# A change to a kernel

A Trainium2 kernel in Tile for eight cores. Each change is traced through the code before it is run; then its result is given, and at the end why.

## The inputs

From the reference program:

~~~python
kernel_name = 'mk_conv_preact_d2_conv_nhwc768_r2_c73782'
~~~

The reference program's inputs, by name, type and shape, before any split over the cores:

~~~text
x: bfloat16 [2, 48, 48, 384]
L0_conv_registers: bfloat16 [16, 384]
L0_conv_qkv_w: bfloat16 [1152, 384]
L0_conv_qkv_b: bfloat16 [1152]
L0_conv_out_w: bfloat16 [384, 384]
L0_conv_out_b: bfloat16 [384]
L1_conv_qkv_w: bfloat16 [1152, 384]
L1_conv_qkv_b: bfloat16 [1152]
L1_conv_proj_w: bfloat16 [384, 384]
L1_conv_proj_b: bfloat16 [384]
L1_conv_rel_pos_h: bfloat16 [63, 32]
L1_conv_rel_pos_w: bfloat16 [63, 32]
~~~

## The kernel

This version passes the check below. Parts that the changes do not touch are left out, as marked.

~~~python
import contextlib
import numpy as np
import ml_dtypes
from concourse import bass, mybir
BF = mybir.dt.bfloat16
F32 = mybir.dt.float32
I32 = mybir.dt.int32
ALU = mybir.AluOpType
AF = mybir.ActivationFunctionType
AX = mybir.AxisListType
C = 384
NH = 12
TOK = 576
NTOK = 2304
BR, BC = 4, 16
NBLK = 9
NK = 236
KT = 118
SCALE = float(1.0 / np.sqrt(32.0))
def input_shard_spec():
    return {}
def _onehot_np():
    pat = np.zeros((2, 64, 18, 16, 8), np.float32)
    for tt in range(18):
        e = (tt % 6) % 2
        for i in range(15):
            pat[:, 32 + i, tt, i, :] = 1.0
        for jj in range(8):
            pat[:, 47 + 8 * e + jj, tt, :, jj] = 1.0
        pat[:, 63, tt] = 1.0
    return pat.reshape(128, NTOK).astype(ml_dtypes.bfloat16)
def _select_np():
    sel = np.zeros((128, 4, 9, 64), np.float32)
    for j in range(4):
        a_, b_, d = [32 * ((j + n) % 4) for n in (1, 2, 3)]
        def add(k, base, hi, col, val):
            if k < 47:
                sel[(base + k) if k < 32 else (d + hi + k - 32), j, g, col] += val
        for g in range(9):
# ... lines 40 to 42 left out
            for i in range(15):
                add(16 * a + i, a_, 2, 32 + i, 1.0)
                add(16 * a + 15, a_, 2, 32 + i, -1.0)
            for jj in range(16):
                add(16 * bp + jj, b_, 17, 47 + jj, 1.0)
                add(16 * a + 15, a_, 2, 47 + jj, 1.0)
            sel[d, j, g, 63] = 1.0
    return sel.reshape(128, 4 * 9 * 64).astype(ml_dtypes.bfloat16)
def _blocks():
    out = []
    for rb in range(3):
        for cb in range(3):
            out.append((4 * rb, 16 * cb, 4 * rb, min(max(16 * cb - 3, 0), 26)))
    return out
def _mask_np():
    m = np.zeros((4, KT, NBLK, 2, 64), np.float32)
    for c in range(4):
        for bi, (qr, qc, kr, kc) in enumerate(_blocks()):
            q = np.arange(64)
            qh, qw = 12 * c + qr + q // 16, qc + q % 16
# ... lines 63 to 68 left out
            )
            ok[kk >= 110] = True
            m[c, :, bi] = ok.reshape(2, KT, 64).transpose(1, 0, 2)
    return m.reshape(4 * KT, NBLK * 128).astype(ml_dtypes.bfloat16)
def _group_np():
    ch = np.arange(C).reshape(3, 128).T
    g = (ch[:, :, None] // 12 == np.arange(32)).astype(np.float32)
    gt = np.zeros((128, C), np.float32)
    gt[:32] = np.arange(C)[None, :] // 12 == np.arange(32)[:, None]
    bm = (np.arange(128)[:, None] // 32 == np.arange(4)).astype(np.float32)
    return np.ascontiguousarray(np.concatenate([g.reshape(128, 96) / 12.0, gt, bm], 1))
def _blockones_np():
    p = np.arange(128) // 32
    same = p[:, None] == p[None, :]
    turned = (p[:, None] + 3) % 4 == p[None, :]
    return np.concatenate([np.eye(128), same, turned], 1).astype(ml_dtypes.bfloat16)
HEADROOM = 70.0
TINY = 1e-35
LOST = 1e-30
PAIRS = [(0, 1), (2, 3), (4, 5), (6, 7), (8, 9), (10, 11)]
ALLC = [list(range(8))]
def kernel(tc, ins, outs):
    nc = tc.nc
    consts = {
        "onehot": nc.inline_tensor(_onehot_np(), name="c_onehot"),
        "select": nc.inline_tensor(_select_np(), name="c_select"),
        "mask": nc.inline_tensor(_mask_np(), name="c_mask"),
        "group": nc.inline_tensor(_group_np(), name="c_group"),
        "ident": nc.inline_tensor(_blockones_np(), name="c_ident"),
    }
    pid = nc.partition_id()
    with tc.sbuf_pool(name="flags", bufs=1) as fp:
        bad = fp.tile([1, 1], I32, name="bad")
        _forward(tc, ins, outs, consts, pid, bad, False)
        flag = nc.values_load(bad[:], min_val=0, max_val=128)
        with tc.If(flag > 0):
            _forward(tc, ins, outs, consts, pid, None, True)
def _forward(tc, ins, outs, consts, pid, bad, slow):
    nc = tc.nc
    blocks = _blocks()
    xf = ins["x"][:, :, :, :].rearrange("b h w c -> (b h w) c")
    of = outs[0][:, :, :, :].rearrange("b h w c -> (b h w) c")
    with contextlib.ExitStack() as st:
        E = mybir.EngineType
        per = st.enter_context(tc.sbuf_pool(name="per", bufs=1))
# ... lines 114 to 116 left out
        ps0 = l0.enter_context(tc.tile_pool(name="ps0", bufs=2, space=bass.MemoryType.PSUM))
        pools = {"p": ps0}
        def ps_s2():
            return ps0.tile([128, 1024], F32, name="T", tag="T")
        def ps_m():
            return pools["p"].tile([128, 512], F32, name="M", tag="M", bufs=4 if pools["p"] is ps0 else 2)
        idb = per.tile([128, 384], BF, name="idb")
        nc.sync.dma_start(out=idb[:], in_=consts["ident"][:, :])
        ident = idb[:, 0:128]
        bones = idb[:, 128:256]
        turned = idb[:, 256:384]
        every = [per.tile([128, 8, TOK], BF, name=f"every{i}") for i in range(3)]
        scr = [e[:].rearrange("p a c -> p (a c)") for e in every]
        kaug = [per.tile([128, NTOK], BF, name=f"kaug{h}") for h in range(6)]
        def stage(h):
            return kaug[h][:].rearrange("p (t c) -> p t c", t=6)
        xin = stage(1)[0:96]
        w0raw, w1raw = [stage(5), stage(4)], [stage(3), stage(2)]
        xh0 = p0.tile([72, 2, C], BF, name="xh0")
        xh1 = p0.tile([72, 2, C], BF, name="xh1")
# ... lines 137 to 147 left out
        def load_raw(eng, qkv, out, raw):
            src = ins[qkv][:, :].rearrange("(t p) c -> p t c", p=128)
            eng.dma_start(out=raw[0][:, 0:3, :], in_=src[:, 0:3, :])
            eng.dma_start(out=raw[0][:, 3:6, :], in_=src[:, 3:6, :])
            eng.dma_start(out=raw[1][:, 0:3, :], in_=src[:, 6:9, :])
            eng.dma_start(out=raw[1][:, 3:6, :], in_=ins[out][:, :].rearrange("(t p) c -> p t c", p=128))
        load_raw(nc.sync, "L0_conv_qkv_w", "L0_conv_out_w", w0raw)
        gall = per.tile([128, 484], F32, name="gall")
        nc.sync.dma_start(out=gall[:], in_=consts["group"][:, :])
        regs = p0.tile([16, C], BF, name="regs")
        nc.sync.dma_start(out=regs[:], in_=ins["L0_conv_registers"][:, :])
        braw = p0.tile([24, 128], BF, name="braw")
# ... lines 160 to 164 left out
        mask = p0.tile([KT, NBLK, 128], BF, name="mask")
# ... lines 166 to 168 left out
        rph = p0.tile([63, 2, 4, 32], BF, name="rph")
# ... lines 170 to 172 left out
        ab = per.tile([128, 60, 128], BF, name="ab")
        ones = per.tile([1, 128], BF, name="ones")
        onesf = p0.tile([128, 128], F32, name="onesf")
        v0 = p0.tile([KT, 2 * NBLK, NH, 33], BF, name="v0")
        vs = p0.tile([128, 7, NH, 33], BF, name="vs")
        dv = l0.enter_context(tc.tile_pool(name="dv", bufs=1, space=bass.MemoryType.DRAM))
        vd = [dv.tile([n, NH * 33], BF, name=f"vd{i}") for i, n in enumerate((480, 672))]
# ... lines 180 to 183 left out
        xraw = p0.tile([128, 3, 864], BF, name="xraw")
# ... lines 185 to 191 left out
        for kt in range(3):
# ... lines 193 to 195 left out
        for kt in range(3):
# ... lines 197 to 200 left out
        def pack_stats(bs, pool, tag, ncol):
            mv = pool.tile([128, 3, 2], F32, name="mv" + tag)
            pay = pool.tile([128, ncol], F32, name="pay" + tag)
            p3 = pay[:, 0:6].rearrange("p (a b) -> p a b", b=2)
            for kt in range(3):
                nc.vector.bn_aggr(mv[:, kt, :], bs[:, kt, :, :].rearrange("p a b -> p (a b)"))
            nc.vector.tensor_tensor(p3[:, :, 1], mv[:, :, 0], mv[:, :, 0], ALU.mult)
            nc.vector.tensor_copy(p3[:, :, 0], mv[:, :, 0])
            nc.vector.tensor_tensor(p3[:, :, 1], p3[:, :, 1], mv[:, :, 1], ALU.add)
            return pay
        half = per.tile([128, 2], F32, name="half")
        nc.gpsimd.memset(half[:], 0.5)
        def root(v):
            nc.gpsimd.tensor_tensor(v, v, half[:, 0 : v.shape[1]], ALU.pow)
        eps_t = {}
        for e in (1e-5, 1e-30):
            eps_t[e] = per.tile([128, 1], F32, name=f"eps{len(eps_t)}")
            nc.vector.memset(eps_t[e][:], e)
        def group_norm(allst, pool, tag, eps, times_r, busy=None):
            tot = pool.tile([128, 6], F32, name="tot" + tag)
# ... lines 221 to 229 left out
            g32 = pool.tile([32, 2], F32, name="g32" + tag)
            nc.vector.tensor_scalar(g32[:], g[0:32, 0:2], 0.25, None, ALU.mult)
            m, e2 = g32[:, 0:1], g32[:, 1:2]
            v = pool.tile([32, 2], F32, name="var" + tag)
# ... lines 234 to 241 left out
            hl = pool.tile([32, 2, 2], BF, name="hl" + tag)
# ... lines 243 to 251 left out
            gs = pool.tile([128, 3, 2], F32, name="gs" + tag)
# ... lines 253 to 256 left out
        gtb = per.tile([32, C], BF, name="gtb")
        nc.gpsimd.tensor_copy(gtb[:], gall[0:32, 96:480])
        tab = per.tile([128, 1], F32, name="tab")
        nc.scalar.activation(tab[:], eps_t[1e-5][:], AF.Sqrt)
        st0 = per.tile([128, 8, 6], F32, name="st0")
        st1 = per.tile([128, 8, 7], F32, name="st1")
        bs0 = p0.tile([128, 3, 2, 6], F32, name="bs0")
        for kt in range(3):
# ... lines 265 to 267 left out
        with tc.collective(replica_groups=ALLC, shared_outs=[st0[:]], sems=1) as cc:
            inc = cc.remote_dma_broadcast_einops(
                st0[:], pay0[:], remote_sem=cc.sems[0], repeat="R p f -> S p R f"
            )
            cc.wait_inc(cc.sems[0], inc, acquire=[st0[:]])
        for kt in range(3):
            nc.scalar.copy(xraw[:, kt, :], sxb[kt][:, 0:864])
        def load_wt(raw, dst, engs, kts=range(3)):
            for kt in kts:
                s = ps_s2()
# ... lines 278 to 287 left out
        w0 = p0.tile([128, 3, 1536], BF, name="w0")
        load_wt(w0raw, w0, [nc.vector.tensor_copy, nc.scalar.copy, None], (0, 1))
        bias = per.tile([128, 24], F32, name="bias")
        bcol = per.tile([128, 24], BF, name="bcol")
# ... lines 292 to 296 left out
        xn = p0.tile([128, 3, 880], BF, name="xn")
        m = ps_m()
        mb = m[:].bitcast(BF)
        for kt in range(3):
            nc.tensor.transpose(mb[:, 16 * kt : 16 * kt + 16], regs[:, kt * 128 : kt * 128 + 128], ident[:16, :16])
        nc.vector.tensor_copy(xn[:, :, 864:880], mb[:, 0:48].rearrange("p (a b) -> p a b", a=3))
        def bias_row(w, bv, bo, name):
# ... lines 304 to 312 left out
            row = per.tile([1, C], BF, name=name)
# ... lines 314 to 318 left out
        for kt in range(3):
# ... lines 320 to 322 left out
        kall = p0.tile([128, 3, 880], BF, name="kall")
        qall = p0.tile([128, 3, TOK], BF, name="qall")
        amx = p0.tile([128, 2, 3], F32, name="amx")
        def gather(dst, src, bi, eng):
            _, _, kr, kc = blocks[bi]
            d = dst[:].rearrange("p k (t x) -> p k t x", t=2)
            for kt in range(3):
                s = src[:, kt, 0:864].rearrange("p (r c) -> p r c", c=48)[:, kr : kr + 10, kc : kc + 22]
                eng.tensor_copy(
                    d[:, kt, :, 0:110].rearrange("p t (r c) -> p t r c", c=22),
                    s.rearrange("p (t r) c -> p t r c", t=2),
                )
            eng.tensor_copy(d[:, :, :, 110:118], src[:, :, 864:880].rearrange("p k (t x) -> p k t x", t=2))
# ... lines 336 to 354 left out
        def v_load(bi):
            _, _, kr, kc = blocks[bi]
            for t in range(2):
                d = vd[min(kr, 1)][0:1]
                tok = (kr + 5 * t - 4 * min(kr, 1)) * 48 + kc
                src = bass.AP(d.tensor, d.offset + tok * 396, [[48 * 396, 5], [396, 22], [1, 396]])
                nc.sync.dma_start(out=v0[0:110, 2 * bi + t].rearrange("p h e -> p (h e)"), in_=src)
        for hg in range(3):
# ... lines 363 to 365 left out
            if hg == 1:
                vr = p0.tile([16, NH, 33], BF, name="vr")
# ... lines 368 to 417 left out
        prod = p0.tile([128, 3, 4], F32, name="prod")
# ... lines 419 to 427 left out
        shift0 = p0.tile([128, 1], F32, name="shift0")
        nc.vector.tensor_reduce(shift0[:], m[:, 0:12], AX.X, ALU.min)
        nc.vector.tensor_scalar(shift0[:], shift0[:], HEADROOM, None, ALU.add)
        min0 = per.tile([128, 5], F32, name="min0")
        nc.vector.memset(min0[:], 1.0)
        xk = per.tile([128, 3, 18, 128], BF, name="xk")
        x1 = per.tile([128, 3, TOK + 2], BF, name="x1")
        xsend = p0.tile([128, 3, TOK], BF, name="xsend")
        kblks = {}
        for bi in range(NBLK):
            kblks[bi] = r0.tile([128, 3, NK], BF, name="kblk", tag="kblk", bufs=NBLK)
# ... lines 439 to 443 left out
        def load_onehot(h):
            g = gate[0]
            nc.vector.tensor_copy(kaug[h][0:1, 0:1], g[0:1, 0, 0:1])
            nc.sync.dma_start(out=kaug[h][:], in_=consts["onehot"][:, :])
        sel = per.tile([128, 4, 9, 64], BF, name="sel")
        def load_sel():
            nc.vector.tensor_copy(sel[0:1, 0, 0, 0:1], gate[0][0:1, 0, 0:1])
            nc.sync.dma_start(out=sel[:], in_=consts["select"][:, :].rearrange("p (a b c) -> p a b c", a=4, b=9))
        def q_of(j, hg, bi):
            qr, qc, _, _ = blocks[bi]
            q = qall[32 * j : 32 * j + 32, hg, :].rearrange("p (r c) -> p r c", c=48)
            return q[:, qr : qr + 4, qc : qc + 16]
        def l0_scores(bi, kblk):
            ps = []
            for jj in range(2):
# ... lines 459 to 471 left out
                p = r0.tile([KT, 2, 384], BF, name="p0t", tag="p0t", bufs=6)
# ... lines 473 to 475 left out
        def l0_mask(bi, p):
            pv = p[:].rearrange("p a (h b) -> p (a h) b", b=128)
            nc.vector.tensor_tensor(pv, pv, mask[:, bi, :].unsqueeze(1).to_broadcast([KT, 6, 128]), ALU.mult)
        def l0_scores_slow(bi, kblk):
# ... lines 480 to 483 left out
            neg = r0.tile([64, NK], F32, name="negs", bufs=1)
# ... lines 485 to 489 left out
            ps = [r0.tile([KT, 2, 384], BF, name="p0t", tag="p0t", bufs=6) for _ in range(2)]
            for hg in range(3):
                for j in range(4):
                    qc = r0.tile([128, 64], BF, name="qcs", bufs=2)
                    P = slice(32 * j, 32 * j + 32)
# ... lines 495 to 497 left out
                    sm = r0.tile([64, NK], F32, name="sms", bufs=2)
                    nc.vector.tensor_tensor(sm[:], m[0:64, 0:NK], neg[:], ALU.add)
                    mx = r0.tile([64, 1], F32, name="mxs", bufs=2)
                    nc.vector.tensor_reduce(mx[:], sm[:], AX.X, ALU.max)
                    nc.vector.tensor_scalar(sm[:], sm[:], mx[:], None, ALU.subtract)
                    e = r0.tile([64, NK], BF, name="es", bufs=2)
# ... lines 504 to 510 left out
        def l0_pv(o, b2, bi, ps):
            for h in range(NH):
                hg, j = h // 4, h % 4
                for t in range(2):
                    nc.tensor.matmul(
                        o[64 * b2 : 64 * b2 + 64, 33 * h : 33 * h + 33],
                        ps[j // 2][:, j % 2, (hg * 2 + t) * 64 : (hg * 2 + t + 1) * 64],
                        v0[:, 2 * bi + t, h, :],
                        start=t == 0,
                        stop=t == 1,
                    )
        def l0_norm(o, ip, n):
            ov = o[:n, 0 : 33 * NH].rearrange("p (h e) -> p h e", e=33)
            rc = r0.tile([128, NH], F32, name="rc0")
# ... lines 525 to 528 left out
            on = r0.tile([128, C], BF, name="on0")
# ... lines 530 to 536 left out
        def l0_turn(n, on):
            m = ps_m()
            mb = m[:].bitcast(BF)
            for kt in range(3):
                nc.tensor.transpose(mb[:, kt * 128 : kt * 128 + n], on[:n, kt * 128 : kt * 128 + 128], ident[:n, :n])
            return mb
        def l0_ot(n, mb):
            ot_ = r0.tile([128, 3, 128], BF, name="oT0")
            nc.vector.tensor_copy(ot_[:, :, 0:n], mb[:, 0:384].rearrange("p (a b) -> p a b", a=3)[:, :, 0:n])
            return ot_
        def l0_proj(n, ot_):
            m = ps_m()
            for ot in range(3):
                for kt in range(3):
                    nc.tensor.matmul(
                        m[:, ot * 128 : ot * 128 + n],
                        w0[:, kt, 1152 + ot * 128 : 1280 + ot * 128],
                        ot_[:, kt, 0:n],
                        start=kt == 0,
                        stop=kt == 2,
                    )
            return m
        def l0_add(bis, m):
            for b2, bi in enumerate(bis):
                qr, qc, _, _ = blocks[bi]
                def blk(ap):
                    return ap.rearrange("p k (r c) -> p k r c", c=48)[:, :, qr : qr + 4, qc : qc + 16]
                a = m[:, 0:384].rearrange("p (k n) -> p k n", k=3)[:, :, 64 * b2 : 64 * b2 + 64]
                nc.vector.tensor_tensor(
                    blk(x1[:, :, 0:TOK]), a.rearrange("p k (r c) -> p k r c", c=16), blk(xraw[:, :, 144:720]), ALU.add
                )
        w1 = per.tile([128, 3, 1536], BF, name="w1")
        ext = per.tile([128, 2, 96], BF, name="ext")
        rev = per.tile([128, 2, 64], BF, name="rev")
        exh = per.tile([128, 60], BF, name="exh")
        relb = per.tile([128, 2], F32, name="relb")
        def l1_consts_a():
            load_wt(w1raw, w1, [nc.scalar.copy] * 3)
            load_onehot(2)
            load_onehot(3)
# ... lines 577 to 591 left out
        def l1_consts_b():
            rq = p0.tile([128, 2, 64], BF, name="rq")
            nc.vector.tensor_tensor(rq[:, :, 0:63], rev[:, :, 0:63], rev[:, :, 0:63], ALU.mult)
            m = ps_m()
            for n in range(2):
                nc.tensor.matmul(m[:, 64 * n : 64 * n + 63], bones, rq[:, n, 0:63], start=True, stop=True)
            nc.vector.tensor_reduce(
                relb[:], m[:, 0:128].rearrange("p (a b) -> p a b", a=2)[:, :, 0:63], AX.X, ALU.max
            )
            nc.vector.tensor_scalar(relb[:], relb[:], 4.0, 1e-30, ALU.mult, ALU.max)
            root(relb[:])
            nc.gpsimd.tensor_tensor(relb[:, 0:1], relb[:, 0:1], relb[:, 1:2], ALU.add)
        def l1_consts_ab(j):
            P = slice(32 * j, 32 * j + 32)
            a, b, d = [32 * ((j + n) % 4) for n in (1, 2, 3)]
            def win(s, n, off, w):
                return bass.AP(s.tensor, s.offset + off, [list(s.ap[0]), [1, n], [1, w]])
            def last(s, n, w):
                return bass.AP(s.tensor, s.offset + 47, [list(s.ap[0]), [1, n], [0, w]])
            eng = nc.gpsimd
# ... lines 612 to 624 left out
        obc = p0.tile([128, 3], F32, name="obc")
        nc.vector.tensor_tensor(obc[:], m[:, 0:3], bias[:, 9:12], ALU.add)
        for kt in range(3):
# ... lines 628 to 632 left out
        with tc.collective(replica_groups=ALLC, shared_outs=[st1[:]] + [e[:] for e in every], sems=4) as cc:
            incs = []
            def send_rows(i):
                t = slice(192 * i, 192 * i + 192)
                for kt in range(3):
                    nc.vector.tensor_copy(
                        xsend[:, i, 192 * kt : 192 * kt + 192].rearrange("p (b v j) -> p v b j", v=4, j=8),
                        x1[:, kt, t].rearrange("p (v b j) -> p v b j", v=4, j=8),
                    )
                incs.append(
                    cc.remote_dma_broadcast_einops(
                        every[i][:], xsend[:, i, :], remote_sem=cc.sems[i], repeat="R p f -> S p R f"
                    )
                )
            bs1 = per.tile([128, 3, 3, 6], F32, name="bs1")
            def stats_rows(i):
                for kt in range(3):
                    nc.vector.bn_stats(bs1[:, kt, i, :], x1[:, kt, 192 * i : 192 * i + 192])
# ... lines 651 to 703 left out
            for i in range(2):
                cc.wait_inc(cc.sems[i], incs[i], acquire=[every[i][:]])
            cc.wait_inc(cc.sems[3], inc1, acquire=[st1[:]])
            cc.wait_inc(cc.sems[2], incs[2], acquire=[every[2][:]])
        l0.close()
        p1 = st.enter_context(tc.sbuf_pool(name="p1", bufs=1))
        r1 = st.enter_context(tc.sbuf_pool(name="r1", bufs=2))
        pools["p"] = st.enter_context(tc.tile_pool(name="pp", bufs=1, space=bass.MemoryType.PSUM))
        def ps_s():
            return pools["p"].tile([128, 1024], F32, name="S", tag="S", bufs=2)
        def ps_o():
            return pools["p"].tile([128, 512], F32, name="O", tag="O", bufs=2)
        v1 = p1.tile([128, 18, 6, 96], BF, name="v1")
        nc.gpsimd.memset(v1[:, :, :, 32:64], 1.0)
        hr = p1.tile([128, 1], F32, name="hr")
        nc.gpsimd.memset(hr[:], HEADROOM)
        def tile_piece(R, i, copy):
            u = 3 * R + i
            copy(
                xk[:, :, 6 * (u // 4) : 6 * (u // 4) + 6, 32 * (u % 4) : 32 * (u % 4) + 32],
                every[i][:, bass.ds((pid & 4) + R, 1), :].rearrange("p a (k b w) -> p (a k) b w", k=3, w=32),
            )
# ... lines 726 to 728 left out
        bq = per.tile([128, 3], F32, name="bq")
        nc.vector.tensor_scalar(bq[:], bias[:, 12:15], SCALE, None, ALU.mult)
        wps = ps_m()
        def keep_busy(n):
            for _ in range(n):
                nc.tensor.matmul(wps[:], ident, ab[:, 0:4, :], start=True, stop=True)
# ... lines 735 to 738 left out
        for kt in range(3):
# ... lines 740 to 743 left out
        for kt in range(3):
            nc.gpsimd.tensor_scalar(w1[:, kt, vcol], w1[:, kt, vcol], rs[:, kt : kt + 1], None, ALU.mult)
        for R in range(4):
            tile_piece(R, 2, nc.vector.tensor_copy)
        kst = [e[:, 0:NTOK] for e in scr]
        qT = p1.tile([128, 3, TOK], BF, name="qT")
        qn = p1.tile([128, 3, TOK], BF, name="qn")
        qsq = p1.tile([128, 3, TOK], BF, name="qsq")
        bqs = p1.tile([128, 3], F32, name="bqs")
        def halves(s):
            return s[:].rearrange("p (a b) -> p a b", a=2)[:, :, 0:288]
# ... lines 755 to 772 left out
        qaug = p1.tile([128, NH, TOK], BF, name="qaug")
        km = p1.tile([128, 3, 6], F32, name="km")
        def q_norm(hg):
            sq, out = qsq[:, hg, :], qn[:, hg, :]
            s = ps_s()
            for hh in range(2):
                nc.tensor.matmul(
                    s[:, hh * 512 : hh * 512 + 288], turned, sq[:, hh * 288 : hh * 288 + 288], start=True, stop=True
                )
            nc.scalar.activation(
                out.rearrange("p (a b) -> p a b", a=2), halves(s), AF.Sqrt, bias=eps_t[1e-30][:]
            )
        def k_mm(hg, tt, n, ps):
            for t0 in range(0, n, 4):
                w = min(4, n - t0)
                for kt in range(3):
                    nc.tensor.matmul(
                        ps[:, t0 * 128 : (t0 + w) * 128],
                        w1[:, kt, C + hg * 128 : C + hg * 128 + 128],
                        xk[:, kt, tt + t0 : tt + t0 + w, :],
                        start=kt == 0,
                        stop=kt == 2,
                    )
        def k_max(hg, i, sq, ps):
            w = sq.shape[1]
            for b0 in range(0, w, 512):
                b1 = min(w, b0 + 512)
                nc.tensor.matmul(ps[:, b0:b1], turned, sq[:, b0:b1], start=True, stop=True)
            nc.vector.tensor_reduce(km[:, hg, i : i + 1], ps[:, 0:w], AX.X, ALU.max)
        def k_shift(hg, n):
            v = p1.tile([128, 1], F32, name=f"v2{hg}")
            nc.vector.tensor_reduce(v[:], km[:, hg, 0:n], AX.X, ALU.max)
            eng = nc.vector
            nc.vector.tensor_scalar(v[:], v[:], 1e-30, None, ALU.max)
            root(v[:])
            eng.tensor_scalar(v[:], v[:], relb[:, 0:1], -1.02, ALU.add, ALU.mult)
            for j in range(4):
                d = 32 * ((j + 3) % 4)
                out, x = qaug[d : d + 1, 4 * hg + j, :], qn[d : d + 1, hg, :]
                eng.tensor_scalar(out, x, v[d : d + 1, :], HEADROOM, ALU.mult, ALU.add)
        def k_dma(hg):
            for j in range(4):
                d = 64 * (j % 2)
                nc.sync.dma_start(out=kaug[2 * hg + j // 2][d : d + 32, :], in_=kst[hg][32 * j : 32 * j + 32, :])
        def v_group(hg, t0, n, ps, evac):
# ... lines 818 to 828 left out
            for pr in range(2):
                vd = v1[:, t0 : t0 + n, 2 * hg + pr, :].rearrange("p t (b e) -> p t b e", e=32)[:, :, 0:3:2, :]
                evac(vd, pv[:, :, 2 * pr : 2 * pr + 2, :])
        def rel_quarter(cq, spread=True):
            if spread:
                banks = [f()[:, 0:432] for f in (ps_m, ps_m, ps_o, ps_o)]
# ... lines 835 to 858 left out
        qB = p1.tile([128, 6, 9, 128], BF, name="qB")
        def sel_mm(out, pr, g, c0, c1):
            for s_ in range(2):
                h = 2 * pr + s_
                nc.tensor.matmul(
                    out[64 * s_ : 64 * s_ + 64, :], sel[:, h % 4, g, :], qaug[:, h, c0:c1], start=True, stop=True
                )
        def q_first():
            qA[0] = r1.tile([128, 9, 448], BF, name="qA", tag="qA", bufs=2)
            for g in range(4):
                ps = ps_m() if g % 2 else ps_o()
                sel_mm(ps[:, 0:448], 0, g, 0, 448)
                if g == 3:
                    for _ in range(24):
                        nc.tensor.matmul(ps[:, 448:512], ident, ab[:, 0, 0:64], start=True, stop=True)
                (nc.vector.tensor_copy if g % 2 else nc.scalar.copy)(qA[0][:, g, :], ps[:, 0:448])
        def v_job(hg, t0):
            v_group(hg, t0, min(4, 18 - t0), ps_m(), nc.vector.tensor_copy)
        def q_jobs(pr):
            def job(g):
                if g == 0 and pr:
                    qA[pr] = r1.tile([128, 9, 448], BF, name="qA", tag="qA", bufs=2)
                ps = ps_m()
                sel_mm(ps[:, 0:448], pr, g, 0, 448)
                nc.vector.tensor_copy(qA[pr][:, g, :], ps[:, 0:448])
            return [(max(0, 18 * (pr - 1)), lambda g=g: job(g)) for g in range(9)]
        def q_late(pr):
            def job(g0):
                ps = ps_m()
                for k in range(3):
                    sel_mm(ps[:, 128 * k : 128 * k + 128], pr, g0 + k, 448, 576)
                nc.vector.tensor_copy(qB[:, pr, g0 : g0 + 3, :], ps[:, 0:384].rearrange("p (a b) -> p a b", a=3))
            return [(0, lambda g0=g0: job(g0)) for g0 in (0, 3, 6)]
        CH = ((0, 1024), (1024, 2048), (2048, 2304))
# ... lines 893 to 895 left out
        def k_first(a):
            ps = ps_s()
            k_mm(0, 6 * a, 6, ps)
            ksl = kst[0][:, 768 * a : 768 * a + 768]
            sq = r1.tile([128, 1024], BF, name="p1t", tag="p1t", bufs=6)
            (nc.scalar.copy if a == 2 else nc.vector.tensor_copy)(ksl, ps[:, 0:768])
            if a == 1:
                nc.gpsimd.tensor_tensor(sq[:, 0:768], ksl, ksl, ALU.mult)
            else:
                nc.scalar.activation(sq[:, 0:768], ps[:, 0:768], AF.Square)
            sqs.append(sq)
# ... lines 907 to 920 left out
        dummy = p1.tile([128, 1], F32, name="dummy")
# ... lines 922 to 928 left out
        def bias_o():
# ... lines 930 to 936 left out
            for hg in range(3):
                nc.vector.tensor_scalar(
                    bcol[:, 18 + hg : 19 + hg], m[:, 2 * hg : 2 * hg + 1], bias[:, 18 + hg : 19 + hg],
                    m[:, 2 * hg + 1 : 2 * hg + 2], ALU.add, ALU.add,
                )
        ob = {}
        def bias_o2():
            ob["1"] = bias_row(w1, 18, 21, "ob1")
        def background(hg):
            spans = [(512 * i, min(NTOK, 512 * i + 512)) for i in range(5)]
            def sqk(i):
                c0, c1 = spans[i]
                return qsq[:].rearrange("p a b -> p (a b)")[:, 512 * (i % 3) : 512 * (i % 3) + c1 - c0]
            def s_job(i):
                ksl = kst[hg][:, slice(*spans[i])]
                nc.gpsimd.tensor_tensor(sqk(i), ksl, ksl, ALU.mult)
            def k_job(i):
                c0, c1 = spans[i]
                ps = ps_m()
                k_mm(hg, c0 // 128, (c1 - c0) // 128, ps)
                nc.vector.tensor_copy(kst[hg][:, c0:c1], ps[:, 0 : c1 - c0])
                if i:
                    s_job(i - 1)
            def n_job(i):
                if i == 2:
                    s_job(4)
                    k_dma(hg)
                k_max(hg, i, sqk(i), ps_m())
            K, N, V = [
                [lambda i=i, f=f: f(i) for i in range(5)] for f in (k_job, n_job, lambda i: v_job(hg, 4 * i))
            ]
            jobs = K[0:3] + [N[0], K[3], N[1], K[4], N[2], N[3], N[4]]
            return jobs + [lambda: k_shift(hg, 5)], V
        sel_q = [(18 * pr + 2 * g - 4, f) for pr in range(6) for g, (_, f) in enumerate(q_jobs(pr)) if pr or g >= 4]
        todo = [lambda t0=t0: v_job(0, t0) for t0 in (8, 12, 16)]
        for hg in (1, 2):
            kjobs, vjobs = background(hg)
            todo += kjobs + vjobs
        todo += [bias_o, bias_o2]
        todo += [f for pr in range(6) for _, f in q_late(pr)]
        def vw(tt, h):
            return v1[:, tt, h // 2, 32 * (h % 2) : 32 * (h % 2) + 64]
        minA = p1.tile([128, 6], F32, name="minA")
        minB = p1.tile([128, 6], F32, name="minB")
        dp = st.enter_context(tc.tile_pool(name="dp", bufs=2, space=bass.MemoryType.DRAM))
        rcB = p1.tile([128, 128], F32, name="rcB")
        nc.vector.memset(rcB[:], 1.0)
        flg = p1.tile([128, 1], F32, name="flg")
        flall = p1.tile([128, 8], F32, name="flall")
        xkf = xk[:].rearrange("p k r t -> p (k r t)")
        yv = [e[:, 0 : 8 * C] for e in scr] + [xkf[:, 0 : 8 * C], xkf[:, 8 * C : 16 * C]]
        yv = [v.rearrange("p (r c) -> p r c", r=8) for v in yv]
        def qs(pr, s_, tt, q0, c0, c1):
            g = (tt // 6) * 3 + (tt % 6) // 2
            P = slice(64 * s_, 64 * s_ + 64)
            return qA[pr][P, g, c0:c1] if q0 == 0 else qB[P, pr, g, c0:c1]
        def ks(pr, s_, tt):
            return kaug[pr][64 * s_ : 64 * s_ + 64, tt * 128 : tt * 128 + 128]
        def heads_fast(q0, n, done):
            LAG = 2
            per_bank = 512 // n
            tiles = []
            for ip in range(6):
                for t0 in range(0, 18, per_bank):
                    tiles.append((ip, list(range(t0, min(18, t0 + per_bank)))))
            os_, ps = {}, {}
            def pv(it):
                ip, tts = tiles[it]
                if ip not in os_:
                    os_[ip] = ps_o()
                o, p = os_[ip], ps.pop(it)
                for i, tt in enumerate(tts):
                    for s_ in range(2):
                        nc.tensor.matmul(
                            o[64 * s_ : 64 * s_ + 64, 0:n],
                            vw(tt, 2 * ip + s_),
                            p[:, 512 * s_ + i * n : 512 * s_ + i * n + n],
                            start=tt == 0,
                            stop=tt == 17,
                        )
                if tts[-1] == 17:
                    done(ip, o)
            waiting = []
            for it, (ip, tts) in enumerate(tiles):
                s = ps_s()
                for i, tt in enumerate(tts):
                    for s_ in range(2):
                        nc.tensor.matmul(
                            s[:, 512 * s_ + i * n : 512 * s_ + i * n + n],
                            ks(ip, s_, tt),
                            qs(ip, s_, tt, q0, 0, n),
                            start=True,
                            stop=True,
                        )
                w = len(tts) * n
                p = r1.tile([128, 1024], BF, name="p1t", tag="p1t", bufs=6)
                nc.scalar.activation(
# ... lines 1034 to 1036 left out
                )
                ps[it] = p
                waiting.append(it)
                tick[0] += 1
                catch_up()
                if len(waiting) >= LAG + 2:
                    if todo:
                        todo.pop(0)()
                    if sel_q and it >= sel_q[0][0]:
                        sel_q.pop(0)[1]()
                    if len(waiting) > LAG:
                        pv(waiting.pop(0))
                        pv(waiting.pop(0))
            for it in waiting:
                pv(it)
        def heads_slow(q0, n, done):
            for ip in range(6):
                while todo and ip == 0:
                    todo.pop(0)()
                while sel_q and sel_q[0][0] <= 18 * ip + 14:
                    sel_q.pop(0)[1]()
                o = ps_o()
                for s_ in range(2):
                    for t0 in range(0, n, 128):
                        slow_head(q0, t0, min(128, n - t0), ip, s_, o)
                done(ip, o)
                catch_up(True)
        def slow_head(q0, t0, w, ip, s_, o):
            def scores(c0, c1):
                s = ps_s()
                for tt in range(c0 // 128, c1 // 128):
                    nc.tensor.matmul(
                        s[:w, tt * 128 - c0 : tt * 128 - c0 + 128], qs(ip, s_, tt, q0, t0, t0 + w), ks(ip, s_, tt),
                        start=True, stop=True,
                    )
                return s
            mx = r1.tile([128, 3], F32, name="mxl")
            for i, (c0, c1) in enumerate(CH):
                s = scores(c0, c1)
                nc.vector.tensor_reduce(mx[:w, i : i + 1], s[:w, 0 : c1 - c0], AX.X, ALU.max)
            nm = r1.tile([128, 1], F32, name="nml")
            nc.vector.tensor_reduce(nm[:w, :], mx[:w, :], AX.X, ALU.max, negate=True)
            for i, (c0, c1) in enumerate(CH):
                s = scores(c0, c1)
                e = r1.tile([128, 1024], BF, name="p1t", tag="p1t", bufs=6)
                nc.scalar.activation(e[:w, 0 : c1 - c0], s[:w, 0 : c1 - c0], AF.Exp, bias=nm[:w, :])
                for u in range(0, (c1 - c0) // 128, 2):
                    m = ps_m()
                    mb = m[:].bitcast(BF)
                    for v in range(2):
                        nc.tensor.transpose(
                            mb[:, v * 128 : v * 128 + w], e[:w, (u + v) * 128 : (u + v + 1) * 128], ident[:w, :w]
                        )
                    pt = r1.tile([128, 2, 128], BF, name="ptl", bufs=1)
                    nc.vector.tensor_copy(pt[:, :, 0:w], mb[:, 0:256].rearrange("p (a b) -> p a b", a=2)[:, :, 0:w])
                    for v in range(2):
                        tt = c0 // 128 + u + v
                        nc.tensor.matmul(
                            o[64 * s_ : 64 * s_ + 64, t0 : t0 + w], vw(tt, 2 * ip + s_), pt[:, v, 0:w],
                            start=tt == 0, stop=tt == 17,
                        )
        late, tick = [], [0]
        def later(delay, fn):
            late.append((tick[0] + delay, fn))
        def catch_up(all_=False):
            while late and (all_ or late[0][0] <= tick[0]):
                late.pop(0)[1]()
        def attend(q0, n):
            oT = r1.tile([128, 3, n], BF, name=f"oT{n}", bufs=1)
            def put(ip, src, rc):
                for s_, ob in ((0, 0), (1, 96)):
                    h = 2 * ip + s_
                    eng = nc.gpsimd if big else nc.vector
                    eng.tensor_tensor(
                        oT[32 * (h % 4) : 32 * (h % 4) + 32, h // 4, 0:n],
                        src[ob : ob + 32, 0:n], rc[ob : ob + 32, 0:n], ALU.mult,
                    )
            def done_small(ip, o):
                for ob, sb in ((0, 32), (96, 64)):
                    nc.vector.tensor_scalar(
                        rcB[ob : ob + 32, 0:n], o[sb : sb + 32, 0:n], TINY, 3e38, ALU.max, ALU.min,
                        accum_out=minB[ob : ob + 32, ip : ip + 1],
                    )
                nc.vector.reciprocal(rcB[:, 0:n], rcB[:, 0:n])
                put(ip, o, rcB)
            def done_big(ip, o):
                osb = r1.tile([128, 448], F32, name="osb")
                nc.vector.tensor_scalar(
                    osb[:], o[:, 0:448], 0.0, 3e38, ALU.add, ALU.min, accum_out=minA[:, ip : ip + 1]
                )
                d1 = dp.tile([2, 448], F32, name="d1")
                d2 = dp.tile([2, 448], F32, name="d2")
                sm = r1.tile([112, 8], F32, name="sm")
                rc = r1.tile([128, 448], F32, name="rc", bufs=1)
                for s_ in range(2):
                    nc.sync.dma_start(out=d1[s_ : s_ + 1, :], in_=osb[32 + 32 * s_ : 33 + 32 * s_, :])
                nc.sync.dma_start(out=sm[:], in_=d1[:].rearrange("s (p f) -> (s p) f", f=8))
                later(7, lambda: recip(sm, d2, rc))
                later(15, lambda: put(ip, osb, rc))
            def recip(sm, d2, rc):
                nc.vector.tensor_scalar(sm[:], sm[:], TINY, None, ALU.max)
                nc.vector.reciprocal(sm[:], sm[:])
                nc.sync.dma_start(out=d2[:].rearrange("s (p f) -> (s p) f", f=8), in_=sm[:])
                for s_, ob in ((0, 0), (1, 96)):
                    nc.sync.dma_start(out=rc[ob : ob + 32, :], in_=d2[s_ : s_ + 1, :].to_broadcast([32, 448]))
            big = n == 448
            done = done_big if big else done_small
            (heads_slow if slow else heads_fast)(q0, n, done)
            return oT
        def finish(q0, n, yall, oT):
            y = (qn if n == 448 else qsq)[:].rearrange("p a b -> p (a b)")[:, 0 : 4 * C]
            y = y.rearrange("p (t c) -> p t c", t=4)
            tts = [(t, min(128, n - t * 128)) for t in range((n + 127) // 128)]
            last = bad is not None and q0 + n == TOK
            dsts = [yall[t][:w] for t, w in tts]
            block = tc.collective(
                replica_groups=ALLC, shared_outs=dsts + [flall[:]] * last, sems=len(tts) + last
            )
            cc, incs = [], []
            def piece(t, w):
                m = ps_m()
                for kt in range(3):
                    nc.tensor.matmul(
                        m[:w, kt * 128 : kt * 128 + 128],
                        x1[:, kt, q0 + t * 128 : q0 + t * 128 + w],
                        ident[:],
                        start=kt == 0,
                        stop=False,
                    )
                nc.tensor.matmul(m[:w, 0:C], ones[:, 0:w], ob["1"][:], start=False, stop=False)
                for kt in range(3):
                    nc.tensor.matmul(
                        m[:w, 0:C], oT[:, kt, t * 128 : t * 128 + w], w1[:, kt, 1152:1536], start=False, stop=kt == 2
                    )
                nc.vector.tensor_copy(y[:w, t, :], m[:w, 0:C])
                if not cc:
                    cc.append(block.__enter__())
                incs.append(
                    cc[0].remote_dma_broadcast_einops(
                        dsts[t], y[:w, t, :], remote_sem=cc[0].sems[t], repeat="R p f -> S p R f"
                    )
                )
            def flags():
                nc.vector.memset(flg[:], 1.0)
                for t, P in ((minA, slice(32, 64)), (minA, slice(64, 96)), (minB, slice(0, 32)), (minB, slice(96, 128))):
                    nc.vector.tensor_reduce(flg[P, :], t[P, :], AX.X, ALU.min)
                nc.vector.tensor_tensor(flg[:], flg[:], pay1[:, 6:7], ALU.min)
                incs.append(
                    cc[0].remote_dma_broadcast_einops(
                        flall[:], flg[:], remote_sem=cc[0].sems[-1], repeat="R p f -> S p (R f)"
                    )
                )
            def store():
                for t, w in tts:
                    cc[0].wait_inc(cc[0].sems[t], incs[t], acquire=[dsts[t]])
                    dst = of.rearrange("(r t) c -> t r c", r=8)[q0 + t * 128 : q0 + t * 128 + w]
                    nc.sync.dma_start(out=dst, in_=yall[t][:w])
                if last:
                    cc[0].wait_inc(cc[0].sems[-1], incs[-1], acquire=[flall[:]])
                block.__exit__(None, None, None)
                if last:
                    nc.vector.tensor_reduce(flg[:], flall[:], AX.X, ALU.min)
                    fb = p1.tile([128, 2], BF, name="fb")
                    nc.vector.memset(fb[:, 1:2], 1.0)
                    nc.vector.tensor_scalar(fb[:, 0:1], flg[:], LOST, None, ALU.is_lt)
                    m = ps_m()
                    nc.tensor.matmul(m[0:1, 0:1], fb[:, 0:1], fb[:, 1:2], start=True, stop=True)
                    nc.vector.tensor_copy(bad[:], m[0:1, 0:1])
            return [lambda t=t, w=w: piece(t, w) for t, w in tts] + [flags] * last + [store]
        oA = attend(0, 448)
        for i, f in enumerate(finish(0, 448, yv[0:4], oA)):
            later(15 + 2 * min(i, 3), f)
        oB = attend(448, 128)
        catch_up(True)
        for f in finish(448, 128, yv[4:5], oB):
            f()
~~~

## The check

Each version is built for the chip and then run in the instruction-level simulator with its race detector on. The run must end, and the outputs must be finite and agree with the reference within bounds. A version can fail by a data race, a semaphore race, a deadlock, NaN or inf, wrong values, a read of memory that it has not written, or a refusal by the build. The simulator fills memory that was never written with NaN and refuses most reads of bytes that still belong to an earlier tile. Tile gives a tile its slot at its first write; tiles of one tag take their slots in the order in which the code first writes them, while other ready work may be reordered; a deadlock over slots is found when the kernel is built. The race detector takes semaphore waits and drains, with what follows from them, as order. Queue order serves between TensorE's matmuls and transposes, except in the row-tile case below; on another engine it does not order a compute instruction's write after an earlier compute instruction's read, whatever the distance. It also counts as data races, when nothing orders them, two engines on one PSUM bank and 32-partition quadrant, reads included; two matmuls from different row tiles of one tiling mode into one bank and quadrant; and two Pool instructions in which different Q7 cores both read or both write the same 16 partitions, the cores being counted from each operand's start partition. A wait on an engine's compute instruction covers its earlier compute instructions. Most reads of SBUF or PSUM bytes last written under another tensor's name are refused, padding included.

## Change 1, to the kernel above

~~~diff
--- before.py
+++ after.py
@@ -82,10 +82,12 @@
     same = p[:, None] == p[None, :]
     turned = (p[:, None] + 3) % 4 == p[None, :]
     return np.concatenate([np.eye(128), same, turned], 1).astype(ml_dtypes.bfloat16)
+CUT = 64
 HEADROOM = 70.0
 TINY = 1e-35
 LOST = 1e-30
 PAIRS = [(0, 1), (2, 3), (4, 5), (6, 7), (8, 9), (10, 11)]
+TT1 = [(0, 128), (128, 128), (256, 128), (384, 64), (448, 128)]
 ALLC = [list(range(8))]
 def kernel(tc, ins, outs):
     nc = tc.nc
@@ -974,6 +976,18 @@
             todo += kjobs + vjobs
         todo += [bias_o, bias_o2]
         todo += [f for pr in range(6) for _, f in q_late(pr)]
+        rt = p1.tile([128, 5, C], BF, name="rt")
+        def resid(t):
+            c0, w = TT1[t]
+            m = ps_m()
+            for kt in range(3):
+                nc.tensor.matmul(
+                    m[:w, kt * 128 : kt * 128 + 128], x1[:, kt, c0 : c0 + w], ident[:],
+                    start=kt == 0, stop=False,
+                )
+            nc.tensor.matmul(m[:w, 0:C], ones[:, 0:w], ob["1"][:], start=False, stop=True)
+            nc.vector.tensor_copy(rt[:w, t, :], m[:w, 0:C])
+        rows = [lambda t=t: resid(t) for t in range(5)]
         def vw(tt, h):
             return v1[:, tt, h // 2, 32 * (h % 2) : 32 * (h % 2) + 64]
         minA = p1.tile([128, 6], F32, name="minA")
@@ -981,8 +995,8 @@
         dp = st.enter_context(tc.tile_pool(name="dp", bufs=2, space=bass.MemoryType.DRAM))
         rcB = p1.tile([128, 128], F32, name="rcB")
         nc.vector.memset(rcB[:], 1.0)
-        flg = p1.tile([128, 1], F32, name="flg")
-        flall = p1.tile([128, 8], F32, name="flall")
+        flg = p1.tile([128, 2], F32, name="flg")
+        flall = p1.tile([128, 16], F32, name="flall")
         xkf = xk[:].rearrange("p k r t -> p (k r t)")
         yv = [e[:, 0 : 8 * C] for e in scr] + [xkf[:, 0 : 8 * C], xkf[:, 8 * C : 16 * C]]
         yv = [v.rearrange("p (r c) -> p r c", r=8) for v in yv]
@@ -1044,6 +1058,8 @@
                         todo.pop(0)()
                     if sel_q and it >= sel_q[0][0]:
                         sel_q.pop(0)[1]()
+                    if rows and n == 448 and it >= 80 and it % 4 == 1:
+                        rows.pop(0)()
                     if len(waiting) > LAG:
                         pv(waiting.pop(0))
                         pv(waiting.pop(0))
@@ -1051,8 +1067,9 @@
                 pv(it)
         def heads_slow(q0, n, done):
             for ip in range(6):
-                while todo and ip == 0:
-                    todo.pop(0)()
+                for jobs in (todo, rows):
+                    while jobs and ip == 0:
+                        jobs.pop(0)()
                 while sel_q and sel_q[0][0] <= 18 * ip + 14:
                     sel_q.pop(0)[1]()
                 o = ps_o()
@@ -1148,64 +1165,59 @@
             y = y.rearrange("p (t c) -> p t c", t=4)
             tts = [(t, min(128, n - t * 128)) for t in range((n + 127) // 128)]
             last = bad is not None and q0 + n == TOK
-            dsts = [yall[t][:w] for t, w in tts]
+            parts = [(t, a, min(w, a + CUT)) for t, w in tts for a in range(0, w, CUT)] if q0 else [(t, 0, w) for t, w in tts]
+            dsts = [yall[t][a:b] for t, a, b in parts]
             block = tc.collective(
-                replica_groups=ALLC, shared_outs=dsts + [flall[:]] * last, sems=len(tts) + last
-            )
-            cc, incs = [], []
+                replica_groups=ALLC, shared_outs=dsts + [flall[:]] * last, sems=len(parts) + last
+            )
+            cc, incs = [], [None] * (len(parts) + 1)
+            def send(i, dst, src, repeat):
+                incs[i] = cc[0].remote_dma_broadcast_einops(dst, src, remote_sem=cc[0].sems[i], repeat=repeat)
             def piece(t, w):
                 m = ps_m()
                 for kt in range(3):
                     nc.tensor.matmul(
-                        m[:w, kt * 128 : kt * 128 + 128],
-                        x1[:, kt, q0 + t * 128 : q0 + t * 128 + w],
-                        ident[:],
-                        start=kt == 0,
-                        stop=False,
-                    )
-                nc.tensor.matmul(m[:w, 0:C], ones[:, 0:w], ob["1"][:], start=False, stop=False)
-                for kt in range(3):
-                    nc.tensor.matmul(
-                        m[:w, 0:C], oT[:, kt, t * 128 : t * 128 + w], w1[:, kt, 1152:1536], start=False, stop=kt == 2
-                    )
-                nc.vector.tensor_copy(y[:w, t, :], m[:w, 0:C])
+                        m[:w, 0:C], oT[:, kt, t * 128 : t * 128 + w], w1[:, kt, 1152:1536], start=kt == 0, stop=kt == 2
+                    )
                 if not cc:
                     cc.append(block.__enter__())
-                incs.append(
-                    cc[0].remote_dma_broadcast_einops(
-                        dsts[t], y[:w, t, :], remote_sem=cc[0].sems[t], repeat="R p f -> S p R f"
-                    )
-                )
+                if last:
+                    flags()
+                nc.vector.tensor_tensor(y[:w, t, :], m[:w, 0:C], rt[:w, 4 if q0 else t, :], ALU.add)
+                for i, (t_, a, b) in enumerate(parts):
+                    if t_ == t:
+                        send(i, dsts[i], y[a:b, t, :], "R p f -> S p R f")
             def flags():
-                nc.vector.memset(flg[:], 1.0)
-                for t, P in ((minA, slice(32, 64)), (minA, slice(64, 96)), (minB, slice(0, 32)), (minB, slice(96, 128))):
-                    nc.vector.tensor_reduce(flg[P, :], t[P, :], AX.X, ALU.min)
-                nc.vector.tensor_tensor(flg[:], flg[:], pay1[:, 6:7], ALU.min)
-                incs.append(
-                    cc[0].remote_dma_broadcast_einops(
-                        flall[:], flg[:], remote_sem=cc[0].sems[-1], repeat="R p f -> S p (R f)"
-                    )
-                )
+                for P in (slice(0, 32), slice(96, 128)):
+                    nc.vector.tensor_reduce(flg[P, 1:2], minB[P, :], AX.X, ALU.min)
+                send(len(parts), flall[:], flg[:], "R p f -> S p (R f)")
             def store():
-                for t, w in tts:
-                    cc[0].wait_inc(cc[0].sems[t], incs[t], acquire=[dsts[t]])
-                    dst = of.rearrange("(r t) c -> t r c", r=8)[q0 + t * 128 : q0 + t * 128 + w]
-                    nc.sync.dma_start(out=dst, in_=yall[t][:w])
                 if last:
-                    cc[0].wait_inc(cc[0].sems[-1], incs[-1], acquire=[flall[:]])
-                block.__exit__(None, None, None)
-                if last:
-                    nc.vector.tensor_reduce(flg[:], flall[:], AX.X, ALU.min)
+                    cc[0].wait_inc(cc[0].sems[-1], incs[len(parts)], acquire=[flall[:]])
+                    nc.vector.tensor_reduce(flg[:, 0:1], flall[:], AX.X, ALU.min)
                     fb = p1.tile([128, 2], BF, name="fb")
                     nc.vector.memset(fb[:, 1:2], 1.0)
-                    nc.vector.tensor_scalar(fb[:, 0:1], flg[:], LOST, None, ALU.is_lt)
+                    nc.vector.tensor_scalar(fb[:, 0:1], flg[:, 0:1], LOST, None, ALU.is_lt)
                     m = ps_m()
                     nc.tensor.matmul(m[0:1, 0:1], fb[:, 0:1], fb[:, 1:2], start=True, stop=True)
                     nc.vector.tensor_copy(bad[:], m[0:1, 0:1])
-            return [lambda t=t, w=w: piece(t, w) for t, w in tts] + [flags] * last + [store]
+                for i, (t, a, b) in enumerate(parts):
+                    cc[0].wait_inc(cc[0].sems[i], incs[i], acquire=[dsts[i]])
+                    c0 = q0 + t * 128
+                    dst = of.rearrange("(r t) c -> t r c", r=8)[c0 + a : c0 + b]
+                    nc.sync.dma_start(out=dst, in_=dsts[i])
+                block.__exit__(None, None, None)
+            return [lambda t=t, w=w: piece(t, w) for t, w in tts] + [store]
+        def flags_a():
+            if bad is not None:
+                nc.vector.memset(flg[:], 1.0)
+                for P in (slice(32, 64), slice(64, 96)):
+                    nc.vector.tensor_reduce(flg[P, 0:1], minA[P, :], AX.X, ALU.min)
+                nc.vector.tensor_tensor(flg[:, 0:1], flg[:, 0:1], pay1[:, 6:7], ALU.min)
         oA = attend(0, 448)
         for i, f in enumerate(finish(0, 448, yv[0:4], oA)):
             later(15 + 2 * min(i, 3), f)
+        later(23, flags_a)
         oB = attend(448, 128)
         catch_up(True)
         for f in finish(448, 128, yv[4:5], oB):
~~~

### Trace

1. Hunks in order.
 - Constants: `CUT = 64`, and `TT1` with five (start, width) pairs.
 - New tile `rt` [128, 5, 384] BF in `p1`; new `resid(t)` (one `ps_m` bank, tag M); list `rows`.
 - `flg` becomes [128, 2], `flall` [128, 16].
 - `heads_fast`: pops `rows` at `it >= 80 and it % 4 == 1`. `heads_slow`: drains `todo`, then `rows`, at ip 0.
 - `finish`: `parts` replaces `tts` for destinations and semaphores; `incs` becomes indexed; `piece` has only the output projection and adds `rt`; `flags` moves into `piece`; `store` handles the flag before the rows, inside the collective.
 - New `flags_a`, queued by `later(23, flags_a)`.

2. Is `ob["1"]` set before `resid` reads it? `todo` holds 3 + 2·(11 + 5) + 2 + 18 = 55 jobs, and `bias_o2` has index 36. In `heads_fast`, `waiting` reaches 4 at it = 3, two are popped, and it reaches 4 again at 5, 7 and so on, so job k runs at it = 3 + 2k. `bias_o2` runs at it = 75. With n = 448, `per_bank` is 1 and there are 108 tiles, so rows run at 81, 85, 89, 93 and 97, all odd and so all inside the branch. All five are emitted. In the slow pass the `for jobs in (todo, rows)` order puts `bias_o2` first. Closed for both passes; `bias_row` is partly left out.

3. Values in `resid`. Matmul kt = 0 with `start` clears the bits of its bank over the quadrants written (four for w = 128, two for w = 64). kt = 1 and 2 write other columns with clear bits, hence overwrite; the `ones` matmul adds over columns 0:384. This follows the zero-region rule in the Trainium skill's PSUM page. `TT1` starts 0, 128, 256, 384, 448 equal `q0 + 128t`, and widths agree with `tts` (128, 128, 128, 64; then 128). `piece` reads `rt[:w, 4 if q0 else t, :]`; t = 3 reads only 64 partitions, which is what was written. No unwritten byte is read.

4. The new sum `tensor_tensor(y, m, rt, ADD)` has one PSUM input and one SBUF input on VectorE, which is legal, and both start at partition 0. `rt` adds one bf16 rounding to the residual, which is about the size of the rounding already in `y`. The projection group now opens with `start=kt == 0` over all 384 columns. That is a complete group.

5. Space. `rt` is 3840 B. Printed tiles with 32 B padding:
 - `per`: `every` 27648, `kaug` 27648, `ab` 15360, `xk` 13824, `w1` 9216, `sel` 4608, `x1` 3488, `gall` 1952, one bias row 768, `idb` 768, `gtb` 768 and small ones, about 108864.
 - `p1`: `v1` 20736, `qT`/`qn`/`qsq` 10368, `qaug` 13824, `qB` 13824, `rt` 3840 and small ones, 63584.
 - `r1`: `p1t` 12288, `qA` 16128, `osb` 3584, `rc` 1792, `oT448` 2688, `oT128` 768, slow tiles and small ones, about 37952.
 - With `bad` 32: 210432, against about 208 KiB in the SBUF page.

 It fits by 2560 B on the printed lines; tiles in left-out lines are not in the sum, so a doubt remains.

6. Order of the late jobs. `attend(0, 448)` ends at tick 108. The `put` of ip 5 is due at 123, the pieces at 123, 125, 127, 129, `store` at 129 and `flags_a` at 131, in list order. `attend(448, 128)` has per_bank 4, five tiles per ip, 30 ticks up to 138. So `flags_a` runs before B's pieces, and `catch_up(True)` would force it anyway. `minA` column 5 was written when ip 5 finished at tick 108. In the slow pass `bad is None` makes it empty.

7. Is `flall` fully defined? `flags_a` memsets both columns to 1.0, then writes column 0 at 32:96 from `minA` and takes the minimum with `pay1`. `flags` writes column 1 at 0:32 and 96:128 from `minB`, the very partitions that `done_small` writes through `accum_out`. The source is [128, 2]; "S p (R f)" gives 8·2 = 16 columns. The final minimum covers the same quantities as before.

8. Parts and semaphores. For q0 = 448, `parts` = (0, 0, 64), (0, 64, 128), so sems = 3; the flag uses index 2, the data 0 and 1. `incs` has length 3. For q0 = 0, sems = 4 and the spare `incs` entry is unused. Each send has its own semaphore and each is waited on once with its own increment, so no wait can be met by another's. `flags` runs once, because B has a single piece, and after `block.__enter__()`.

9. Could the new wait order hang? Every core sends the flag, then both halves, before `store` waits on anything. The waits are 2, 0, 1 and need nothing that comes after a wait. No cycle.

10. `store` now overwrites `flg[:, 0:1]` before `block.__exit__`, while the broadcast of `flg` may still be reading it for other cores. Arrival of all eight contributions in the local `flall` proves only that this core's own copy landed. The ordering must come from the dependency on the broadcast instruction itself: it reads the tile `flg`, the later `tensor_reduce` writes it, and Tile records that write-after-read and generates the semaphore wait. `flg` is an ordinary local source, not one of `shared_outs`, so it is covered by that tracking. The Trainium skill does not say how a remote broadcast reports its source reads, so a small doubt stays. The read of `flall` comes after `wait_inc(..., acquire=[flall[:]])`, as the row stores use their own acquired slices.

11. The remaining access: the two `dsts` are disjoint partition halves of `yv[4]`, over the `xk` bytes, whose last reading jobs are in `todo` long before. B's block is entered after A's `__exit__` at tick 129 or later. The stores read `dsts[i]` after that part's own wait, and output rows `c0 + a : c0 + b` cover 448:512 and 512:576.

12. Weighing: no certain fault. The riskiest new access is the overwrite of `flg` in the open collective, closed by Tile's tracking of the broadcast's read of `flg`; next is space, with 2560 B left in the printed sum. The forecast is that the version passes.

Verdict before the run: it passes the check (chance of passing: 73 in 100).

### Result

The version passed the check.

## Why change 1 passed

A near version was refused by the build:

~~~text
ValueError: Not enough space for pool "r1" with 36.4375 kb per partition, max_allocated=0 in MemoryType.SB. There was 36.1875 kb per partition left
Pool allocated at kernel.py:816
~~~

From that version to this one:

~~~diff
--- before.py
+++ after.py
@@ -977,5 +977,5 @@
         todo += [bias_o, bias_o2]
         todo += [f for pr in range(6) for _, f in q_late(pr)]
-        rt = p1.tile([128, 5, C], F32, name="rt")
+        rt = p1.tile([128, 5, C], BF, name="rt")
         def resid(t):
             c0, w = TT1[t]
~~~

The tightest place is SBUF space, and `rt = p1.tile([128, 5, C], BF, name="rt")` keeps it right. Five rows of 384 bf16 values take 3840 B per partition. In F32 they take 7680 B, and the near version differs in that dtype alone.

The refusal names pool `r1`, opened after `p1`, so it is `r1` that no longer fits: it needs 36.4375 kb (37312 B) where 36.1875 kb (37056 B) is left, 256 B short. Halving `rt` returns 3840 B, so 40896 B is left and `r1` clears by 3584 B.

The printed tiles give 37312 B exactly without the slow tiles: `p1t` 12288, `qA` 16128, `osb` 3584, `rc` 1792, the two `oT` tiles 3456 and `sm` 64. The refused pass is therefore likely the fast one. The slow pass adds `mxl`, `nml` and `ptl`, 640 B, and still fits.

The rule comes from the message: each pool must fit in what earlier pools leave. The order of `flg` rewrite and broadcast rests on Tile's dependency tracking; the passing run, with the race detector on, reports nothing there.

On a chip. No chip run of this version is shown, and a pass in the simulator leaves that open.

The trace in hindsight. The forecast was right. Step 5 decided it, by adding up the space.

Step 5 is false in "It fits by 2560 B": by the message the margin is 3584 B for the likely fast pass. Its `r1` figure of 37952 includes the 640 B of slow tiles, while its `p1` figure includes `fb`, which only the fast pass allocates. Its printed sum without `r1` also leaves 40512 B where the message implies 40896 B; that 384 B gap is unexplained.

The pass settles the doubt about unseen tiles in step 5 and, for the simulator only, the doubt about the broadcast's source reads in step 10. Step 2 rested partly on `bias_row`, which is partly left out.

To carry over. When a change adds a tile to a nearly full SBUF pool, add up in bytes what the pools opened after it still need, separately for each pass that allocates them, and check the new tile's dtype first.
